# Moving semaphore clears off the block ends and into the GpSimd streams of the front stage and the final attention stage

A Trainium2 kernel in raw Bass, reviewed for correctness before it was run.

## The reference

~~~python
import numpy as np
import jax
import jax.numpy as jnp
def _softmax(x, axis=-1):
    return jax.nn.softmax(x, axis=axis)
def _gelu(x):
    return jax.nn.gelu(x, approximate=True)
def _silu(x):
    return jax.nn.silu(x)
def _sigmoid(x):
    return jax.nn.sigmoid(x)
def _layernorm(x, axis=-1, eps=1e-05):
    m = jnp.mean(x, axis=axis, keepdims=True)
    v = jnp.var(x, axis=axis, keepdims=True)
    return (x - m) / jnp.sqrt(v + eps)
def _scatter_add(tgt, idx, src, axis=0):
    return tgt.at[idx].add(src)
def _segment_sum(src, seg, n):
    return jax.ops.segment_sum(src, seg, n)
kernel_name = 'mk_recurrent_d1_jaxref_r4_88aa77'
def setup_inputs(seed: int=0):
    np.random.seed(seed)
    _w = jnp.asarray
    def _L0_attn_setup():
        import jax, jax.numpy as jnp
        import numpy as np
        B, L, D = (2, 512, 256)
        H, HD = (16, 64)
        LD = 64
        key = jax.random.key(seed)
        ks = jax.random.split(key, 6)
        s = lambda fan_in: 1.0 / np.sqrt(fan_in)
        x_bld = jax.random.normal(ks[0], (B, L, D), dtype=jnp.float32)
        Wq = jax.random.normal(ks[1], (D, H, HD), dtype=jnp.float32) * s(D)
        Wkv_down = jax.random.normal(ks[2], (D, LD), dtype=jnp.float32) * s(D)
        Wk_up = jax.random.normal(ks[3], (LD, H, HD), dtype=jnp.float32) * s(LD)
        Wv_up = jax.random.normal(ks[4], (LD, H, HD), dtype=jnp.float32) * s(LD)
        Wout = jax.random.normal(ks[5], (H, HD, D), dtype=jnp.float32) * s(H * HD)
        return {'x_bld': x_bld, 'Wq': Wq, 'Wkv_down': Wkv_down, 'Wk_up': Wk_up, 'Wv_up': Wv_up, 'Wout': Wout}
    _L0_attn_in = _L0_attn_setup()
    def _L0_ffn_setup():
        import jax, jax.numpy as jnp
        import numpy as np
        DIM = 256
        DEPTH = 2
        HEADS = 8
        DIM_HEAD = 64
        WINDOW = 128
        INNER = HEADS * DIM_HEAD
        HID = int(DIM * 4 * 2 / 3)
        B, N = (2, 2048)
        QK_SCALE = 8.0
        def shift_token(t):
            t1, t2 = jnp.split(t, 2, axis=-1)
            t2 = jnp.pad(t2, ((0, 0), (1, 0), (0, 0)))[:, :-1]
            return jnp.concatenate([t1, t2], axis=-1)
        def l2norm(t):
            return t / jnp.clip(jnp.linalg.norm(t, axis=-1, keepdims=True), 1e-12)
        def rotate_half(x):
            x1, x2 = jnp.split(x, 2, axis=-1)
            return jnp.concatenate([-x2, x1], axis=-1)
        def rotary_xpos(q, k):
            n = q.shape[-2]
            half_idx = jnp.arange(0, DIM_HEAD, 2, dtype=jnp.float32)
            inv_freq = 1.0 / 10000.0 ** (half_idx / DIM_HEAD)
            t = jnp.arange(n, dtype=jnp.float32)
            freqs = t[:, None] * inv_freq[None, :]
            freqs = jnp.concatenate([freqs, freqs], axis=-1)
            base = (half_idx + 0.4 * DIM_HEAD) / (1.4 * DIM_HEAD)
            power = (t - n // 2) / float(WINDOW // 2)
            scale = base[None, :] ** power[:, None]
            scale = jnp.concatenate([scale, scale], axis=-1)
            cos, sin = (jnp.cos(freqs), jnp.sin(freqs))
            q = q * cos * scale + rotate_half(q) * sin * scale
            k = k * cos / scale + rotate_half(k) * sin / scale
            return (q, k)
        def local_attention(q, k, v):
            b, h, n, d = q.shape
            w = n // WINDOW
            bq = q.reshape(b, h, w, WINDOW, d) * QK_SCALE
            bk = k.reshape(b, h, w, WINDOW, d)
            bv = v.reshape(b, h, w, WINDOW, d)
            def look_around(t):
                p = jnp.pad(t, ((0, 0), (0, 0), (1, 0), (0, 0), (0, 0)))
                return jnp.concatenate([p[:, :, :w], p[:, :, 1:]], axis=3)
            bk, bv = (look_around(bk), look_around(bv))
            bt = jnp.arange(n).reshape(w, WINDOW)
            btp = jnp.pad(bt, ((1, 0), (0, 0)), constant_values=-1)
            btk = jnp.concatenate([btp[:w], btp[1:]], axis=1)
            sim = jnp.einsum('bhwid,bhwjd->bhwij', bq, bk)
            i = bt[:, :, None]
            j = btk[:, None, :]
            mask = (i < j) | (i > j + WINDOW) | (j == -1)
            sim = jnp.where(mask, -jnp.finfo(sim.dtype).max, sim)
            attn = jax.nn.softmax(sim, axis=-1)
            out = jnp.einsum('bhwij,bhwjd->bhwid', attn, bv)
            return out.reshape(b, h, n, d)
        def _layer(x, wqkv, qs, ksc, wo, lg, lb, w1, b1, w2, b2):
            b, n, _ = x.shape
            h = shift_token(x)
            qkv = h @ wqkv
            q, k, v = jnp.split(qkv, 3, axis=-1)
            to_heads = lambda t: t.reshape(b, n, HEADS, DIM_HEAD).transpose(0, 2, 1, 3)
            q, k, v = (to_heads(q), to_heads(k), to_heads(v))
            q = l2norm(q) * qs
            k = l2norm(k) * ksc
            q, k = rotary_xpos(q, k)
            o = local_attention(q, k, v)
            o = o.transpose(0, 2, 1, 3).reshape(b, n, INNER)
            x = x + o @ wo
            h = shift_token(x)
            mu = h.mean(-1, keepdims=True)
            var = h.var(-1, keepdims=True)
            h = (h - mu) / jnp.sqrt(var + 1e-05) * lg + lb
            h = h @ w1 + b1
            a, g = jnp.split(h, 2, axis=-1)
            h = a * jax.nn.gelu(g, approximate=False)
            x = x + h @ w2 + b2
            return x
        key = jax.random.key(seed)
        ks = jax.random.split(key, 6)
        return {'x': jax.random.normal(ks[0], (B, N, DIM), jnp.float32), 'wqkv': jax.random.normal(ks[1], (DEPTH, DIM, 3 * INNER), jnp.float32) * 0.02, 'q_scale': jnp.ones((DEPTH, DIM_HEAD), jnp.float32), 'k_scale': jnp.ones((DEPTH, DIM_HEAD), jnp.float32), 'wo': jax.random.normal(ks[2], (DEPTH, INNER, DIM), jnp.float32) * 0.02, 'ln_g': jnp.ones((DEPTH, DIM), jnp.float32), 'ln_b': jnp.zeros((DEPTH, DIM), jnp.float32), 'w1': jax.random.normal(ks[3], (DEPTH, DIM, 2 * HID), jnp.float32) * 0.02, 'b1': jnp.zeros((DEPTH, 2 * HID), jnp.float32), 'w2': jax.random.normal(ks[4], (DEPTH, HID, DIM), jnp.float32) * 0.02, 'b2': jnp.zeros((DEPTH, DIM), jnp.float32)}
    _L0_ffn_in = _L0_ffn_setup()
    _d = {'L0_attn_x_bld': _L0_attn_in['x_bld'], 'L0_attn_Wq': _L0_attn_in['Wq'], 'L0_attn_Wkv_down': _L0_attn_in['Wkv_down'], 'L0_attn_Wk_up': _L0_attn_in['Wk_up'], 'L0_attn_Wv_up': _L0_attn_in['Wv_up'], 'L0_attn_Wout': _L0_attn_in['Wout'], 'L0_ffn_wqkv': _L0_ffn_in['wqkv'], 'L0_ffn_q_scale': _L0_ffn_in['q_scale'], 'L0_ffn_k_scale': _L0_ffn_in['k_scale'], 'L0_ffn_wo': _L0_ffn_in['wo'], 'L0_ffn_ln_g': _L0_ffn_in['ln_g'], 'L0_ffn_ln_b': _L0_ffn_in['ln_b'], 'L0_ffn_w1': _L0_ffn_in['w1'], 'L0_ffn_b1': _L0_ffn_in['b1'], 'L0_ffn_w2': _L0_ffn_in['w2'], 'L0_ffn_b2': _L0_ffn_in['b2']}
    _x0 = _d['L0_attn_x_bld']
    _d['L0_attn_x_bld'] = jax.random.normal(jax.random.fold_in(jax.random.key(seed), 1), (4, 1024, 256), dtype=_x0.dtype)
    del _x0
    return _d
def reference(L0_attn_x_bld, L0_attn_Wq, L0_attn_Wkv_down, L0_attn_Wk_up, L0_attn_Wv_up, L0_attn_Wout, L0_ffn_wqkv, L0_ffn_q_scale, L0_ffn_k_scale, L0_ffn_wo, L0_ffn_ln_g, L0_ffn_ln_b, L0_ffn_w1, L0_ffn_b1, L0_ffn_w2, L0_ffn_b2):
    def _L0_attn_ref(x_bld, Wq, Wkv_down, Wk_up, Wv_up, Wout):
        import jax, jax.numpy as jnp
        import numpy as np
        B, L, D = (2, 512, 256)
        H, HD = (16, 64)
        LD = 64
        q_blhd = jnp.einsum('bld,dhk->blhk', x_bld, Wq)
        latent_bll = jnp.einsum('bld,dc->blc', x_bld, Wkv_down)
        k_blhd = jnp.einsum('blc,chk->blhk', latent_bll, Wk_up)
        v_blhd = jnp.einsum('blc,chk->blhk', latent_bll, Wv_up)
        attn = jnp.einsum('bqhd,bkhd->bhqk', q_blhd, k_blhd) / jnp.sqrt(jnp.asarray(HD, dtype=x_bld.dtype))
        l = x_bld.shape[1]
        mask = (jnp.arange(l)[None, :] <= jnp.arange(l)[:, None])[None, None]
        neg_inf = jnp.finfo(attn.dtype).min
        attn = jax.nn.softmax(jnp.where(mask, attn, neg_inf), axis=-1)
        y_blhd = jnp.einsum('bhqk,bkhd->bqhd', attn, v_blhd)
        return jnp.einsum('bqhd,hdo->bqo', y_blhd, Wout)
    def _L0_ffn_ref(x, wqkv, q_scale, k_scale, wo, ln_g, ln_b, w1, b1, w2, b2):
        import jax, jax.numpy as jnp
        import numpy as np
        DIM = 256
        DEPTH = 2
        HEADS = 8
        DIM_HEAD = 64
        WINDOW = 128
        INNER = HEADS * DIM_HEAD
        HID = int(DIM * 4 * 2 / 3)
        B, N = (2, 2048)
        QK_SCALE = 8.0
        def shift_token(t):
            t1, t2 = jnp.split(t, 2, axis=-1)
            t2 = jnp.pad(t2, ((0, 0), (1, 0), (0, 0)))[:, :-1]
            return jnp.concatenate([t1, t2], axis=-1)
        def l2norm(t):
            return t / jnp.clip(jnp.linalg.norm(t, axis=-1, keepdims=True), 1e-12)
        def rotate_half(x):
            x1, x2 = jnp.split(x, 2, axis=-1)
            return jnp.concatenate([-x2, x1], axis=-1)
        def rotary_xpos(q, k):
            n = q.shape[-2]
            half_idx = jnp.arange(0, DIM_HEAD, 2, dtype=jnp.float32)
            inv_freq = 1.0 / 10000.0 ** (half_idx / DIM_HEAD)
            t = jnp.arange(n, dtype=jnp.float32)
            freqs = t[:, None] * inv_freq[None, :]
            freqs = jnp.concatenate([freqs, freqs], axis=-1)
            base = (half_idx + 0.4 * DIM_HEAD) / (1.4 * DIM_HEAD)
            power = (t - n // 2) / float(WINDOW // 2)
            scale = base[None, :] ** power[:, None]
            scale = jnp.concatenate([scale, scale], axis=-1)
            cos, sin = (jnp.cos(freqs), jnp.sin(freqs))
            q = q * cos * scale + rotate_half(q) * sin * scale
            k = k * cos / scale + rotate_half(k) * sin / scale
            return (q, k)
        def local_attention(q, k, v):
            b, h, n, d = q.shape
            w = n // WINDOW
            bq = q.reshape(b, h, w, WINDOW, d) * QK_SCALE
            bk = k.reshape(b, h, w, WINDOW, d)
            bv = v.reshape(b, h, w, WINDOW, d)
            def look_around(t):
                p = jnp.pad(t, ((0, 0), (0, 0), (1, 0), (0, 0), (0, 0)))
                return jnp.concatenate([p[:, :, :w], p[:, :, 1:]], axis=3)
            bk, bv = (look_around(bk), look_around(bv))
            bt = jnp.arange(n).reshape(w, WINDOW)
            btp = jnp.pad(bt, ((1, 0), (0, 0)), constant_values=-1)
            btk = jnp.concatenate([btp[:w], btp[1:]], axis=1)
            sim = jnp.einsum('bhwid,bhwjd->bhwij', bq, bk)
            i = bt[:, :, None]
            j = btk[:, None, :]
            mask = (i < j) | (i > j + WINDOW) | (j == -1)
            sim = jnp.where(mask, -jnp.finfo(sim.dtype).max, sim)
            attn = jax.nn.softmax(sim, axis=-1)
            out = jnp.einsum('bhwij,bhwjd->bhwid', attn, bv)
            return out.reshape(b, h, n, d)
        def _layer(x, wqkv, qs, ksc, wo, lg, lb, w1, b1, w2, b2):
            b, n, _ = x.shape
            h = shift_token(x)
            qkv = h @ wqkv
            q, k, v = jnp.split(qkv, 3, axis=-1)
            to_heads = lambda t: t.reshape(b, n, HEADS, DIM_HEAD).transpose(0, 2, 1, 3)
            q, k, v = (to_heads(q), to_heads(k), to_heads(v))
            q = l2norm(q) * qs
            k = l2norm(k) * ksc
            q, k = rotary_xpos(q, k)
            o = local_attention(q, k, v)
            o = o.transpose(0, 2, 1, 3).reshape(b, n, INNER)
            x = x + o @ wo
            h = shift_token(x)
            mu = h.mean(-1, keepdims=True)
            var = h.var(-1, keepdims=True)
            h = (h - mu) / jnp.sqrt(var + 1e-05) * lg + lb
            h = h @ w1 + b1
            a, g = jnp.split(h, 2, axis=-1)
            h = a * jax.nn.gelu(g, approximate=False)
            x = x + h @ w2 + b2
            return x
        for l in range(DEPTH):
            x = _layer(x, wqkv[l], q_scale[l], k_scale[l], wo[l], ln_g[l], ln_b[l], w1[l], b1[l], w2[l], b2[l])
        return x
    x = L0_attn_x_bld
    xn = _layernorm(x, axis=-1)
    s = _L0_attn_ref(xn, L0_attn_Wq, L0_attn_Wkv_down, L0_attn_Wk_up, L0_attn_Wv_up, L0_attn_Wout)
    g = _silu(_L0_ffn_ref(xn, L0_ffn_wqkv, L0_ffn_q_scale, L0_ffn_k_scale, L0_ffn_wo, L0_ffn_ln_g, L0_ffn_ln_b, L0_ffn_w1, L0_ffn_b1, L0_ffn_w2, L0_ffn_b2))
    x = x + s * g
    return x
_drawn_inputs = setup_inputs
def setup_inputs(seed=0):
    import zlib
    import numpy as np
    out = dict(_drawn_inputs(seed))
    spreads = {'L0_ffn_q_scale': (1.0, 0.6),
     'L0_ffn_k_scale': (1.0, 0.6),
     'L0_ffn_ln_g': (1.0, 0.6),
     'L0_ffn_ln_b': (0.0, 0.8),
     'L0_ffn_b1': (0.0, 0.8),
     'L0_ffn_b2': (0.0, 2.0)}
    factors = {'L0_ffn_wqkv': 8.0, 'L0_ffn_wo': 8.0, 'L0_ffn_w1': 8.0, 'L0_ffn_w2': 8.0}
    for name, (base, spread) in spreads.items():
        noise = np.random.default_rng([zlib.crc32(name.encode()), seed]).standard_normal(out[name].shape)
        drawn = base * np.exp(spread * noise) if base else spread * noise
        out[name] = jnp.asarray(drawn.astype(out[name].dtype))
    for name, factor in factors.items():
        out[name] = (out[name] * factor).astype(out[name].dtype)
    return out
~~~

## The kernel before

This version passed the check below.

Parts that the change does not touch are left out, as marked.

~~~python
from contextlib import ExitStack
import numpy as np
import concourse.bass as bass
from concourse import mybir
F32 = mybir.dt.float32
F32R = mybir.dt.float32r
ALU = mybir.AluOpType
ACT = mybir.ActivationFunctionType
AX_X = mybir.AxisListType.X
P = 128
B, N, D = 4, 1024, 256
KD = D // P
NT = N // P
CH = 512
NC = N // CH
SB = 4
QN = SB * NC
TC = CH // P
DH = 64
LH = 8
LP = LH // 2
INNER = LH * DH
DEPTH = 2
HID = 682
HT = -(-HID // P)
HW = -(-HID // HT)
HREM = HID - (HT - 1) * HW
GH = 16
GP = GH // 2
EPS = 1e-5
NEG = -1e30
BIG = 3e38
SLOTS = 5
# ... lines 34 to 47 left out
def semaphores(nc, ctx, prefix, names):
    return {n: ctx.enter_context(nc.semaphore(prefix + n)) for n in names.split()}
def clear(nc, sems):
    with nc.Block() as block:
        @block.gpsimd
        def _(pool):
            for sem in sems.values():
                pool.sem_clear(sem)
def forget(pool, sems):
    for sem in sems.values():
        pool.sem_clear(sem)
def three(pe, out, pairs, start=True, stop=True):
    last, n = None, len(pairs)
    for i, (wh, wl, xh, xl) in enumerate(pairs):
# ... lines 62 to 68 left out
        def _(pool):
            pool.memset(ident[:, :], 0.0).then_inc(s["const"], 1)
            pool.memset(ones[:, :], 1.0 / D).then_inc(s["const"], 1)
            pool.memset(eps[:, :], EPS).then_inc(s["const"], 1)
            pool.wait_ge(s["const"], 3)
            pool.affine_select(out=ident[:, :], in_=ident[:, :], compare_op=ALU.not_equal, fill=1.0,
                               base=0, pattern=[[-1, P]], channel_multiplier=1).then_inc(s["const"], 1)
            pool.wait_ge(s["const"], 4)
    clear(nc, s)
def stage_front(nc, x, A, G, xnorm, turns, kept, ident, eps, small, wqkv, ps):
    (wqkv_d, q_scale, k_scale, wo, ln_g, ln_b, w1, b1, w2, b2, rot) = A
    Wq, Wkv_down, Wk_up, Wv_up, Wout = G
    gq, go = kept
    Wq_hi, Wq_lo = wqkv
    b1c, mask = small["b1"], small["mask"]
    H2, HD_, HALF = DH // 2, GH * DH, 3 * INNER // 2
    with ExitStack() as ctx:
        sb = lambda n, sh, dt=F32: ctx.enter_context(nc.sbuf_tensor(n, sh, dt))
        s = semaphores(nc, ctx, "f_", "x_in0 x_in1 x_in2 x_in3 stats moments dev rstd xn xnT copied load rot_in w_in0 w_in1 w_in2 w_in3 "
                       "whi wlo zero masked scaled tab tq tk turned g g_out o o_out g_in turns0 turns1 xn_out0 "
                       "xn_out1 xn_out2 xn_out3 gq go")
        xtok = sb("f_xtok", [P, B, NT, D])
        xT = sb("f_xT", [P, B, KD, N])
        bst = sb("f_bst", [P, B, NT, 6])
        mv = sb("f_mv", [P, B, NT, 2])
        dev = sb("f_dev", [P, B, NT])
        rstd = sb("f_rstd", [P, B, NT])
        raw = sb("f_rot", [P, NT, 6, H2])
        qsc = sb("f_qsc", [P, DEPTH, 2, DH])
        tab = sb("f_tab", [P, DEPTH, NT, 4, DH])
        st = sb("f_st", [P, 2 * KD, HALF])
        wq_s = sb("f_wq", [P, KD, HD_])
        wk_s = sb("f_wk", [DH, HD_])
        wv_s = sb("f_wv", [DH, HD_])
        wo_s = sb("f_wo", [P, GP, D])
        wqT = sb("f_wqT", [P, GP, D])
        wkT = sb("f_wkT", [P, GP, DH])
        wvT = sb("f_wvT", [P, GP, DH])
        gq_s = sb("f_gq", [P, KD, HD_])
        go_s = sb("f_go", [P, GP, D])
        NB = KD * NC
        with nc.Block() as block:
            @block.sync
            def _(sp):
                def tokens(b):
                    sp.dma_start(xtok[:, b, :, :], x[b].rearrange("(t p) d -> p t d", p=P)).then_inc(s[f"x_in{b}"], 16)
                def projection(k):
                    for i in range(2):
# ... lines 117 to 132 left out
                tokens(3)
                sp.wait_ge(s["tab"], 8)
                sp.dma_start(turns[0].rearrange("t p f -> p t f"), tab[:, 0, :, :, :].rearrange("p t s d -> p t (s d)")
                             ).then_inc(s["turns0"], 16)
                with nc.allow_non_contiguous_dma(reason="bias columns"):
                    for l in range(DEPTH):
                        for i in range(2):
                            sp.dma_start(b1c[0:HW, l, i, 0:HT - 1], b1[l, i * HID:i * HID + (HT - 1) * HW].rearrange(
                                "(k p) -> p k", p=HW)).then_inc(s["load"], 16)
                            sp.dma_start(b1c[0:HREM, l, i, HT - 1:HT], b1[l, i * HID + (HT - 1) * HW:(i + 1) * HID
                                                                          ].rearrange("(k p) -> p k", p=HREM)
                                         ).then_inc(s["load"], 16)
                    for dst, src in ((small["b2"], b2), (small["lg"], ln_g), (small["lb"], ln_b)):
                        sp.dma_start(dst[:, :, :], src.rearrange("l (k p) -> p l k", p=P)).then_inc(s["load"], 16)
                for b in range(B):
                    sp.wait_ge(s["copied"], NB * (b + 1))
                    sp.dma_start(xnorm[b], xT[:, b, :, :]).then_inc(s[f"xn_out{b}"], 16)
                    if b == 1:
                        sp.wait_ge(s["g_out"], 4)
                        sp.dma_start(gq, gq_s[:, :, :]).then_inc(s["gq"], 16)
                        sp.wait_ge(s["tab"], 8 * DEPTH)
                        sp.dma_start(turns[1].rearrange("t p f -> p t f"),
                                     tab[:, 1, :, :, :].rearrange("p t s d -> p t (s d)")).then_inc(s["turns1"], 16)
                    if b == 2:
                        sp.wait_ge(s["o_out"], 4)
                        sp.dma_start(go, go_s[:, :, :]).then_inc(s["go"], 16)
                sp.wait_ge(s["load"], 16 * 11)
                for name in ("turns0", "turns1", "gq", "go", "xn_out0", "xn_out1", "xn_out2", "xn_out3"):
                    sp.wait_ge(s[name], 16)
            @block.vector
            def _(dve):
                def moments(b):
                    dve.wait_ge(s[f"x_in{b}"], 16)
                    for t in range(NT):
                        dve.bn_stats(bst[:, b, t, :], xtok[:, b, t, :]).then_inc(s["stats"], 1)
# ... lines 168 to 177 left out
                def weights(k):
                    for n in (2 * k, 2 * k + 1):
                        cols = slice(n % 2 * HALF, (n % 2 + 1) * HALF)
                        dve.wait_ge(s[f"w_in{n}"], 16)
                        dve.tensor_copy(Wq_hi[:, k, cols], st[:, n, :]).then_inc(s["whi"], 1)
                        dve.wait_ge(s["whi"], n + 1)
                        dve.tensor_tensor(Wq_lo[:, k, cols], st[:, n, :], Wq_hi[:, k, cols], ALU.subtract
                                          ).then_inc(s["wlo"], 1)
                moments(0)
                dve.wait_ge(s["rot_in"], 16 * (2 * DEPTH + 1))
# ... lines 188 to 196 left out
                norms(3)
                dve.wait_ge(s["wlo"], 4)
            @block.gpsimd
            def _(pool):
                pool.memset(mask[:, :], 0.0).then_inc(s["zero"], 1)
                pool.wait_ge(s["scaled"], 1)
                for l in range(DEPTH):
                    for i in range(2):
                        for h in range(2):
                            own = qsc[:, l, i:i + 1, h * H2:(h + 1) * H2].to_broadcast([P, NT, H2])
                            other = qsc[:, l, i:i + 1, (1 - h) * H2:(2 - h) * H2].to_broadcast([P, NT, H2])
                            pool.tensor_tensor(tab[:, l, :, 2 * i, h * H2:(h + 1) * H2], raw[:, :, 3 * i, :], own,
                                               ALU.mult).then_inc(s["tab"], 1)
                            pool.tensor_tensor(tab[:, l, :, 2 * i + 1, h * H2:(h + 1) * H2], raw[:, :, 3 * i + 1 + h, :],
                                               other, ALU.mult).then_inc(s["tab"], 1)
                pool.wait_ge(s["zero"], 1)
                for k, sign in enumerate((1, -1, 1)):
                    pool.affine_select(out=mask[:, k * P:(k + 1) * P], in_=mask[:, k * P:(k + 1) * P],
                                       compare_op=ALU.is_ge, fill=NEG, base=0, pattern=[[sign, P]],
                                       channel_multiplier=-sign).then_inc(s["masked"], 1)
                pool.wait_ge(s["masked"], 3)
            @block.tensor
            def _(pe):
                def tokens(b):
                    for kt in range(KD):
                        for c in range(NC):
                            if b:
                                pe.wait_ge(s["copied"], NB * (b - 1) + kt * NC + c + 1)
                            for t in range(TC):
                                g = c * TC + t
                                pe.wait_ge(s["xn"], NT * b + g + 1)
                                last = pe.transpose(ps[:, kt * NC + c, t * P:(t + 1) * P], xtok[:, b, g, kt * P:(kt + 1) * P],
                                                    ident[:, :])
                            last.then_inc(s["xnT"], 1)
                def turn():
                    pe.wait_ge(s["g_in"], 16 * 4)
                    for j in range(GP):
                        for k in range(KD):
                            last = pe.transpose(ps[:, 4 + j // 2, (j % 2) * D + k * P:(j % 2) * D + (k + 1) * P],
                                                wq_s[:, k, j * P:(j + 1) * P], ident[:, :])
                        if j % 2:
                            last.then_inc(s["tq"], 1)
                    for i, src in enumerate((wk_s, wv_s)):
# ... lines 240 to 253 left out
                def outputs():
                    pe.wait_ge(s["g_out"], 4)
                    for i in range(4):
                        for j in (2 * i, 2 * i + 1):
# ... lines 258 to 270 left out
            def _(act):
# ... lines 272 to 274 left out
                def tokens(b):
                    for i in range(NB):
                        act.wait_ge(s["xnT"], NB * b + i + 1)
                        act.activation(xT[:, b, i // NC, (i % NC) * CH:(i % NC + 1) * CH], ps[:, i, :],
                                       ACT.Copy).then_inc(s["copied"], 1)
                def turn():
                    for i in range(4):
# ... lines 282 to 288 left out
                def queries():
                    for k in range(KD):
                        for a in range(2):
                            i = 2 * k + a
                            act.wait_ge(s["g"], i + 1)
                            act.activation(gq_s[:, k, :].rearrange("p (j a n) -> p j a n", j=GP, a=2)[:, :, a, :],
                                           ps[:, 4 + i, :].rearrange("p (j n) -> p j n", j=GP), ACT.Copy,
                                           scale=DH ** -0.5).then_inc(s["g_out"], 1)
                def outputs():
                    for i in range(4):
                        act.wait_ge(s["o"], i + 1)
                        act.activation(go_s[:, 2 * i:2 * i + 2, :], ps[:, 4 + i, :].rearrange("p (j n) -> p j n", j=2),
                                       ACT.Copy).then_inc(s["o_out"], 1)
                deviations(0)
                tokens(0)
                turn()
                deviations(1)
                tokens(1)
                queries()
                deviations(2)
                tokens(2)
                outputs()
                deviations(3)
                tokens(3)
                act.preload_act_table_set("natural_log_exp_and_others")
        clear(nc, s)
class Flow:
    PIECES, FIRST = 12, 4
    TILES = ("load", "split", "proj", "norm", "val", "turn", "scores", "share", "scale", "flip", "copy0", "copy1", "weigh", "divide")
    DUE = {
        "sp": {
               "bring": (-71.18, -50.07, -31.63, -31.61, -31.59, -31.37, -26.68, -25.02, -46.96, -40.92, -32.58, -32.53, -31.16, -29.51, -27.04, -26.73, -25.86, -25.06, -23.34, -23.23),
               "load": -32.91, "xload": -24.87, "store": -21.4},
        "pe": {"proj": -3.61, "val": -3.23, "turn": -2.22, "scores": (-1.88, -1.86), "weigh": -0.13, "wo": 3.61,
               "mean": 4.08, "var": 4.31, "centre": 4.44, "up": (4.93, 5.06, 5.3, 5.59, 5.6, 6.04),
               "down": (5.61, 6.15, 6.37, 6.64, 6.77, 7.09), "flip": (-0.91, -0.63)},
        "act": {"split": -3.96, "proj": -3.23, "norm": -2.43, "val": -2.7, "turn": -1.76, "divide": 0.33, "mean": 4.63,
               "var": 4.68, "centre": 4.89, "up": (5.24, 5.53, 5.74, 5.99, 6.05, 6.38),
               "gate": (5.43, 5.63, 6.04, 6.18, 6.73, 6.91), "scores": (-1.28, -1.05), "copy0": -0.33},
        "dve": {
               "bring": (-45.52, -19.69, -5.05, -2.52, -1.94, -1.57, 3.74, 5.76, -3.83, -3.79, -3.5, -3.48, 1.48, 1.77, 2.68, 2.73, 3.1, 4.26, 5.43, 5.81),
               "scores": (-1.3, -1.26), "proj": -3.03, "turn": -1.62, "wo": 4.14, "mean": 4.44, "centre": 4.8,
               "up": (5.38, 5.54, 5.85, 6.21, 6.26, 6.66), "out": 7.68, "share": (-1.14, -0.81), "copy1": -0.26,
               "divide": 0.64, "low": 4.93},
        "pool": {"split": -12.69, "norm": -11.35, "var": -4, "gate": (-3.44, -2.97, -2.53, -2.48, -2.23, -1.63),
               "scale": (-9.9, -9.39)},
    }
    BANKS = {"proj": (2, "dve", "proj"), "val": (1, "act", "val"), "turn": (2, "dve", "turn"), "scores": (2, "act", "scores"),
# ... lines 337 to 382 left out
def layers(nc, hold, ahead, A, small, wqkv_parts, turns, xnorm, mid, state, ident, ones, eps, ps):
# ... lines 384 to 386 left out
    T, Q, PIECES, FIRST = flow.T, flow.Q, flow.PIECES, flow.FIRST
    H2, NV, NA, NP, HALF = DH // 2, 5, 3, 3, 3 * INNER // 2
    with ExitStack() as ctx:
        sb = lambda n, sh, dt=F32: ctx.enter_context(nc.sbuf_tensor(n, sh, dt))
# ... lines 391 to 411 left out
        PP = sb("l_pp", [P, NP, 4, 2 * P])
        PT = sb("l_pt", [P, 4, 2, 2, 2, P])
# ... lines 414 to 471 left out
        with nc.Block() as block:
            @block.sync
            def _(sp):
                def load(g):
                    l, b, t = place_of(g)
                    src = (xnorm, mid)[l][b]
# ... lines 478 to 482 left out
                    first = 1 if t == 0 else 0
                    sp.dma_start(xt[:, g % 2, 0, :], src[:, 0, t * P:(t + 1) * P]).then_inc(s[f"x_in{g % 2}"], 16)
                    sp.dma_start(xt[:, g % 2, 1, first:P], src[:, 1, t * P - 1 + first:(t + 1) * P - 1]
                                 ).then_inc(s[f"x_in{g % 2}"], 16)
                    sp.dma_start(tab[:, g % 2, :, :, :].rearrange("p i c d -> p (i c d)"), turns[l, t]
                                 ).then_inc(s[f"tab_in{g % 2}"], 16)
                def bring(n):
                    if n >= FIRST + 2:
                        sp.wait_ge(s["wlo"], cut(n - 2))
                    src, view, _, _ = piece(n)
                    if n % PIECES == 10:
# ... lines 494 to 529 left out
            def _(pe):
                def proj(g, bank):
                    if g == B * NT:
                        pe.wait_ge(s["wlo"], cut(PIECES + 3))
                    pe.wait_ge(s["xlo"], g + 1)
                    for i in range(2):
# ... lines 536 to 539 left out
                def val(g, bank):
                    cols = slice(2 * INNER, 3 * INNER)
                    if g == B * NT:
                        pe.wait_ge(s["wlo"], cut(PIECES + 3))
                    pe.wait_ge(s["xlo"], g + 1)
                    three(pe, ps[:, bank, :], [(xh[:, g % 2, k, :], xl[:, g % 2, k, :], Wq_hi[:, k, cols],
# ... lines 546 to 591 left out
                def project(q, bank):
                    pe.wait_ge(s["clo"], TC * (q + 1))
                    if q % (B * NC) == 0:
                        pe.wait_ge(s["wlo"], cut(PIECES * (q // (B * NC)) + 5))
                    for m in range(KD):
                        f = slice(m * P, (m + 1) * P)
                        three(pe, ps[:, bank + m, :], [(Wo_hi[:, k, f], Wo_lo[:, k, f], ch[:, k, :], cl[:, k, :])
                                                       for k in range(LP)]).then_inc(s["wo"], 1)
                def mean(q, bank):
                    pe.wait_ge(s["xw"], KD * (q + 1))
# ... lines 602 to 618 left out
                def up(q, j, bank):
                    mj = rows_of(j)
                    if j == 0:
                        pe.wait_ge(s["hlo"], KD * (q + 1))
                        if q % (B * NC) == 0:
                            pe.wait_ge(s["wlo"], cut(PIECES * (q // (B * NC)) + 9))
                    for at, i, sem in ((0, 1, "upg"), (1, 0, "upa")):
                        f = slice(i * HID + j * HW, i * HID + j * HW + mj)
# ... lines 627 to 791 left out
            def _(dve):
                def bring(n):
# ... lines 794 to 801 left out
                    for i, (src, hi, lo) in enumerate(split_parts(n)):
                        before = cut(n - 1) + i
                        dve.tensor_copy(hi, src).then_inc(s["whi"], 1)
                        dve.wait_ge(s["whi"], before + 1)
                        dve.tensor_tensor(lo, src, hi, ALU.subtract).then_inc(s["wlo"], 1)
                def rot(g, bank):
                    dve.wait_ge(s["sq"], g + 1)
# ... lines 809 to 851 left out
                def copy(g, bank):
# ... lines 853 to 859 left out
                    dve.tensor_copy(dst, src).then_inc(s["pt1"], 1)
                def divide(g, bank):
                    dve.wait_ge(s["chi"], g + 1)
                    cols = slice(g % TC * P, (g % TC + 1) * P)
                    dve.tensor_tensor(cl[:, :, cols], ps[:, bank, :].rearrange("p (j q) -> p j q", j=LP), ch[:, :, cols],
                                      ALU.subtract).then_inc(s["clo"], 1)
                def residual(q, bank):
                    dve.wait_ge(s["xw_in"], 16 * (q + 1))
                    for k in range(KD):
                        dve.wait_ge(s["wo"], KD * q + k + 1)
                        dve.tensor_tensor(xw[:, k, 1:CH + 1], ps[:, bank + k, :], xw[:, k, 1:CH + 1], ALU.add
                                          ).then_inc(s["xw"], 1)
# ... lines 872 to 936 left out
            def _(pool):
                def split(g):
                    pool.wait_ge(s["xhi"], g + 1)
                    pool.tensor_tensor(xl[:, g % 2, :, :], xt[:, g % 2, :, :], xh[:, g % 2, :, :], ALU.subtract
# ... lines 941 to 994 left out
def stage_g(nc, s, over, first_in, room, x, kept, xnorm, state, out, ident, ps):
    with ExitStack() as ctx:
        sb = lambda n, sh, dt=F32: ctx.enter_context(nc.sbuf_tensor(n, sh, dt))
# ... lines 998 to 1002 left out
class Plan:
    DUE = {
# ... lines 1005 to 1016 left out
    BANKS = {"latent": (1, "dve", "latent"), "values": (1, "act", "values"), "query": (2, "dve", "query"),
# ... lines 1018 to 1020 left out
    LEAD = {"split_x": (1,), "latent": (2,), "values": (2,), "query": (3, 4, 7, 7)}
    def __init__(self):
# ... lines 1023 to 1028 left out
        U, Z = len(self.units), B * NC
# ... lines 1030 to 1046 left out
    def anchor(self, event):
        kind, n = event[:2]
        W = 2 * TC
# ... lines 1050 to 1089 left out
def attend_g(nc, s, over, first_in, x, xnorm, state, out, ident, ps, weights, consts):
# ... lines 1091 to 1094 left out
    NS, Z, W = len(steps), B * NC, 2 * TC
    NPT, NSUM, NCU, NCF = 4, 3, 3, 3
    with ExitStack() as ctx:
        sb = lambda n, sh, dt=F32: ctx.enter_context(nc.sbuf_tensor(n, sh, dt))
        two = lambda n, sh: (sb(n + "_hi", sh, F32R), sb(n + "_lo", sh, F32R))
        xnh, xnl = two("g_x", [P, KD, CH])
        lath, latl = two("g_lat", [P, 2, N])
        latV = sb("g_latV", [P, 2, NT, DH])
        qh, ql = two("g_q", [P, 3, 4, CH])
        fT = sb("g_fT", [P, KD, CH])
        xtok = sb("g_xtok", [P, TC, D])
        total = sb("g_total", [P, NSUM, 2, CH])
        shift = sb("g_shift", [P, 2, P])
        most = sb("g_most", [P, 2, 2, 4, 2])
        R = sb("g_r", [P, 2, 4, P], F32R)
        r0 = sb("g_r0", [P, CH])
        ctxu = sb("g_ctxu", [P, NCU, CH])
        ctxf = sb("g_ctxf", [P, NCF, CH])
        ch, cl = two("g_ctx", [P, GP, CH])
        one = sb("g_one", [P, P])
        kd, xn, PT, gq_s, go_s = first_in
        latf = xn[0:DH, 0, :]
        def half_of(u):
            return (2 * (u // W) + units[u][2]) % 3
        def keys_of(u, kb):
            n = (units[u][1] + 1) * P
            return slice(kb * CH, min(n, (kb + 1) * CH))
        done = {"latent": lambda z: ("latlo", z + 1), "values": lambda z: ("v", z + 1),
                "query": lambda z, h: ("qlo", 2 * (4 * z + h + 1)),
                "scores": lambda u, jp, kb: ("mx", plan.n_scores[("scores", u, jp, kb)] + 1),
                "shift": lambda u: ("r", u + 1), "step": lambda i: ("ex", i + 1),
                "weigh": lambda i: ("ev", steps[i][0] + 1), "total": lambda u: ("ctx", u + 1),
                "wout": lambda z: ("prod", KD * (z + 1)), "back": lambda z: ("y", 2 * (z + 1))}
        def diag_before(e):
            return sum(1 for o in plan.score_list[:plan.n_scores[e]] if o[3] == plan.tail(o[1]))
        def summed(i):
            u, k = steps[i]
            n = i - first[u]
            if units[u][1] == 0:
                return plan.sums_before(u) + 1
            return plan.sums_before(u) + max(n, 1)
        def wide_before(u):
            return sum(1 for v in range(u) if plan.tail(v))
        with nc.Block() as block:
            @block.sync
            def _(sp):
# ... lines 1141 to 1144 left out
                def load_gate(z):
                    if z:
                        sp.wait_ge(s["back"], z)
                    sp.dma_start(fT[:, :, :], state[z // NC, :, :, z % NC * CH:(z % NC + 1) * CH]).then_inc(s["f_in"], 16)
                def load_x(z):
                    if z:
                        sp.wait_ge(s["out"], 16 * z)
                    sp.dma_start(xtok[:, :, :], x[z // NC, z % NC * CH:(z % NC + 1) * CH].rearrange(
                        "(t p) d -> p t d", p=P)).then_inc(s["x_in"], 16)
                load_gate(0)
                load_x(0)
# ... lines 1156 to 1167 left out
            def _(pe):
# ... lines 1169 to 1246 left out
                def wout(z, bank):
                    pe.wait_ge(s["clo"], W * (z + 1))
                    if z == 0:
                        pe.wait_ge(s["olo"], 1)
                    for m in range(KD):
                        f = slice(m * P, (m + 1) * P)
                        three(pe, ps[:, bank + m, :], [(Oh[:, j, f], Ol[:, j, f], ch[:, j, :], cl[:, j, :])
                                                       for j in range(GP)]).then_inc(s["wo"], 1)
                def back(z, bank):
                    pe.wait_ge(s["prod"], KD * (z + 1))
                    for t in range(TC):
                        for m in range(KD):
                            last = pe.transpose(ps[:, bank + t // 2, (t % 2) * D + m * P:(t % 2) * D + (m + 1) * P],
                                                fT[:, m, t * P:(t + 1) * P], ident[:, :])
                    last.then_inc(s["back"], 1)
                for e in plan.program["pe"]:
                    for before in plan.before[e]:
                        sem, value = done[before[0]](*before[1:])
                        pe.wait_ge(s[sem], value)
                    if e[0] == "latent":
                        latent(e[1], plan.bank[e])
# ... lines 1268 to 1286 left out
            def _(act):
# ... lines 1288 to 1294 left out
                def gate(z):
                    act.wait_ge(s["f_in"], 16 * (z + 1))
                    act.activation(fT[:, :, :], fT[:, :, :], ACT.Silu).then_inc(s["silu"], 1)
                    act.preload_act_table_set("natural_log_exp_and_others")
                def split_x(z):
# ... lines 1300 to 1340 left out
                def guess(u, bank):
# ... lines 1342 to 1346 left out
                    act.activation(r0[:, :], r0[:, :], ACT.Exp, scale=-1.0).then_inc(s["r0"], 1)
                def divide(u):
                    b, t, g = units[u]
                    act.wait_ge(s["ctx"], u + 1)
                    if u // W:
                        act.wait_ge(s["wo"], KD * (u // W))
                    act.activation(ch[:, 4 * g:4 * g + 4, t % TC * P:(t % TC + 1) * P],
                                   ctxf[:, u % NCF, :].rearrange("p (j q) -> p j q", j=4), ACT.Copy).then_inc(s["chi"], 1)
# ... lines 1355 to 1376 left out
            def _(dve):
# ... lines 1378 to 1415 left out
                def largest(e, bank):
# ... lines 1417 to 1426 left out
                    if kb == plan.tail(u):
# ... lines 1428 to 1430 left out
                        dve.wait_ge(s["masked"], diag_before(e) + 1)
                    dve.tensor_reduce(to, ps[:, bank:bank + 2, 0:n], AX_X, ALU.max, negate=True).then_inc(s["mx"], 1)
                    if plan.tail(u) and jp == 3 and kb == plan.tail(u):
                        dve.wait_ge(s["mx"], plan.n_scores[e] + 1)
# ... lines 1435 to 1442 left out
                def normalise(u, bank):
# ... lines 1444 to 1450 left out
                    if u >= NCF:
                        dve.wait_ge(s["clo"], u - NCF + 1)
                    dve.scalar_tensor_tensor(out=ctxf[:, u % NCF, :], in0=ctxu[:, u % NCU, :], scalar=-1.0,
                                             in1=ps[:, bank, :], op0=ALU.mult, op1=ALU.mult).then_inc(s["ctx"], 1)
                def gate(z, bank):
                    dve.wait_ge(s["silu"], z + 1)
                    for m in range(KD):
                        dve.wait_ge(s["wo"], KD * z + m + 1)
                        dve.tensor_tensor(fT[:, m, :], ps[:, bank + m, :], fT[:, m, :], ALU.mult).then_inc(s["prod"], 1)
                def residual(z, bank):
                    dve.wait_ge(s["x_in"], 16 * (z + 1))
                    dve.wait_ge(s["back"], z + 1)
                    for i in range(2):
                        these = xtok[:, 2 * i:2 * i + 2, :]
# ... lines 1465 to 1469 left out
                        latent(e[1], plan.bank[e])
                    elif e[0] == "query":
                        query(e[1], e[2], plan.bank[e])
                    elif e[0] == "scores":
                        largest(e, plan.bank[e])
                    elif e[0] == "shift":
                        rows(e[1], plan.bank[e])
                    elif e[0] == "scale":
                        normalise(e[1], plan.bank["total", e[1]])
                    elif e[0] == "wout":
                        gate(e[1], plan.bank[e])
                    elif e[0] == "back":
                        residual(e[1], plan.bank[e])
            @block.gpsimd
            def _(pool):
                pool.memset(one[:, :], 0.0).then_inc(s["one"], 1)
                pool.memset(mask[:, :], 0.0).then_inc(s["mask"], 1)
                pool.memset(ones64[:, :], 1.0).then_inc(s["ones"], 1)
                pool.wait_ge(s["mask"], 1)
                pool.affine_select(out=mask[:, CH - P:CH], in_=mask[:, CH - P:CH], compare_op=ALU.is_ge, fill=NEG,
                                   base=0, pattern=[[-1, P]], channel_multiplier=1).then_inc(s["mask"], 1)
                forget(pool, over)
                def split_x(z):
                    pool.wait_ge(s["xhi"], z + 1)
                    pool.tensor_tensor(xnl[:, :, :], xn[:, :, :], xnh[:, :, :], ALU.subtract).then_inc(s["xlo"], 1)
                def add(i):
                    u, k = steps[i]
                    n = i - first[u]
                    pool.wait_ge(s["ex"], i + 1)
                    here = PT[:, i % NPT, :, :]
                    if n == 0:
                        view = here.rearrange("p a (j q) -> p (a j) q", q=P)
                        pool.affine_select(out=view, in_=view, compare_op=ALU.is_ge, fill=0.0, base=0,
                                           pattern=[[0, 8], [1, P]], channel_multiplier=-1).then_inc(s["sel"], 1)
                        if units[u][1]:
                            return
                        pool.wait_ge(s["sel"], u + 1)
                    to = total[:, u % NSUM, :, :]
                    if n <= 1 and u >= NSUM:
                        pool.wait_ge(s["ls"], u - NSUM + 1)
                    if n == 0:
                        pool.tensor_copy(to, here).then_inc(s["sum"], 1)
                    elif n == 1:
                        pool.wait_ge(s["sel"], u + 1)
                        pool.tensor_tensor(to, PT[:, (i - 1) % NPT, :, :], here, ALU.add).then_inc(s["sum"], 1)
                    else:
                        pool.wait_ge(s["sum"], plan.sums_before(u) + n - 1)
                        pool.tensor_tensor(to, to, here, ALU.add).then_inc(s["sum"], 1)
                def divide(u):
                    b, t, g = units[u]
                    pool.wait_ge(s["chi"], u + 1)
                    cols = slice(t % TC * P, (t % TC + 1) * P)
                    pool.tensor_tensor(cl[:, 4 * g:4 * g + 4, cols], ctxf[:, u % NCF, :].rearrange("p (j q) -> p j q", j=4),
                                       ch[:, 4 * g:4 * g + 4, cols], ALU.subtract).then_inc(s["clo"], 1)
                for e in plan.program["pool"]:
                    if e[0] == "split_x":
                        split_x(e[1])
                    elif e[0] == "step":
                        add(e[1])
                    elif e[0] == "divide":
                        divide(e[1])
        clear(nc, s)
def build(nc, x, Wq, Wkv_down, Wk_up, Wv_up, Wout, wqkv, q_scale, k_scale, wo, ln_g, ln_b, w1, b1, w2, b2,
          rot, out):
    dram = lambda n, sh: nc.dram_tensor(n, sh, F32).ap()
    xnorm, mid, state = (dram(n, [B, P, KD, N]) for n in ("xnorm", "mid", "state"))
    turns = dram("turns", [DEPTH, NT, P, 4 * DH])
    kept = dram("g_queries", [P, KD, GH * DH]), dram("g_outputs", [P, GP, D])
    with ExitStack() as ctx:
        ident = ctx.enter_context(nc.sbuf_tensor("ident", [P, P], F32))
        ones = ctx.enter_context(nc.sbuf_tensor("ones", [P, P], F32))
        eps = ctx.enter_context(nc.sbuf_tensor("eps", [P, 1], F32))
        ps = ctx.enter_context(nc.psum_tensor("ps", [P, 8, CH], F32))
        setup(nc, ident, ones, eps, semaphores(nc, ctx, "s_", "const"))
        with ExitStack() as early:
            sb = lambda n, sh, dt=F32: early.enter_context(nc.sbuf_tensor(n, sh, dt))
            probs, tokens, down = sb("g_pt", [P, 4, 2, CH]), sb("g_xn", [P, KD, CH]), sb("g_kd", [P, KD, DH])
        room = lambda some: some.enter_context(nc.sbuf_tensor("g_early", [P, 8 * CH + KD * CH + KD * DH], F32))
        staged = probs[:, :, :, :].rearrange("p n a c -> p (n a c)")
        gq_s = staged[:, 0:2 * GH * DH].rearrange("p (k n) -> p k n", k=KD)
        go_s = staged[:, 2 * GH * DH:4 * GH * DH].rearrange("p (j n) -> p j n", j=GP)
        with ExitStack() as layer:
            sb = lambda n, sh, dt=F32: layer.enter_context(nc.sbuf_tensor(n, sh, dt))
# ... lines 1553 to 1555 left out
            A = (wqkv, q_scale, k_scale, wo, ln_g, ln_b, w1, b1, w2, b2, rot)
            stage_front(nc, x, A, (Wq, Wkv_down, Wk_up, Wv_up, Wout), xnorm, turns, kept, ident, eps, small, parts, ps)
            gs = semaphores(nc, ctx, "g_", "kd_in gq_in go_in khi klo ghi glo ohi olo mask one pick selr ones silu zero xn_in x_in "
                                    "f_in xhi xlo lat lathi latf latlo vt v q qhi qlo sc masked mx comb tr r st ex sel sum pv "
                                    "ev ls ln r0 nw1 nw2 ctx chi clo wo prod back y out")
# ... lines 1561 to 1565 left out
_INS = ["L0_attn_x_bld", "L0_attn_Wq", "L0_attn_Wkv_down", "L0_attn_Wk_up", "L0_attn_Wv_up", "L0_attn_Wout",
        "L0_ffn_wqkv", "L0_ffn_q_scale", "L0_ffn_k_scale", "L0_ffn_wo", "L0_ffn_ln_g", "L0_ffn_ln_b",
        "L0_ffn_w1", "L0_ffn_b1", "L0_ffn_w2", "L0_ffn_b2"]
def kernel(**inputs):
# ... lines 1570 to 1575 left out
    for name in _INS:
        a = _np.ascontiguousarray(inputs[name])
        arrays[f"in_{name}_dram"] = a
        args.append(nc.dram_tensor(f"in_{name}_dram", a.shape, _mybir.dt.from_np(a.dtype), kind="ExternalInput").ap())
    rot = rotary_tables()
    arrays["rotary_dram"] = rot
    args.append(nc.dram_tensor("rotary_dram", rot.shape, _mybir.dt.from_np(rot.dtype), kind="ExternalInput").ap())
    args.append(nc.dram_tensor("out_0_dram", (B, N, D), _mybir.dt.float32, kind="ExternalOutput").ap())
# ... lines 1584 to 1587 left out
~~~

## The change

The kernel clears the semaphores of `stage_front` and `attend_g` in a separate block after each of these two stages, and that block costs time at the stage boundary. The change splits the semaphores of `stage_front` and `attend_g` into a group whose work ends early and a `late` group. GpSimd clears the early group inside the running block, once `copied` or `clo` reaches its final count, so only the short `late` group is left for the closing `clear`. The clear of the previous stage's semaphores in `attend_g` also moves from the start of the GpSimd program to just after `("divide", 2)`.

~~~diff
--- before.py
+++ after.py
@@ -86,8 +86,10 @@
         sb = lambda n, sh, dt=F32: ctx.enter_context(nc.sbuf_tensor(n, sh, dt))
         s = semaphores(nc, ctx, "f_", "x_in0 x_in1 x_in2 x_in3 stats moments dev rstd xn xnT copied load rot_in w_in0 w_in1 w_in2 w_in3 "
                        "whi wlo zero masked scaled tab tq tk turned g g_out o o_out g_in turns0 turns1 xn_out0 "
                        "xn_out1 xn_out2 xn_out3 gq go")
+        late = "tab copied load g_out o_out whi wlo turns0 turns1 gq go xn_out0 xn_out1 xn_out2 xn_out3".split()
+        over, last = ({n: sem for n, sem in s.items() if (n in late) == some} for some in (False, True))
         xtok = sb("f_xtok", [P, B, NT, D])
         xT = sb("f_xT", [P, B, KD, N])
         bst = sb("f_bst", [P, B, NT, 6])
         mv = sb("f_mv", [P, B, NT, 2])
@@ -214,8 +216,10 @@
                     pool.affine_select(out=mask[:, k * P:(k + 1) * P], in_=mask[:, k * P:(k + 1) * P],
                                        compare_op=ALU.is_ge, fill=NEG, base=0, pattern=[[sign, P]],
                                        channel_multiplier=-sign).then_inc(s["masked"], 1)
                 pool.wait_ge(s["masked"], 3)
+                pool.wait_ge(s["copied"], NB * B)
+                forget(pool, over)
             @block.tensor
             def _(pe):
                 def tokens(b):
                     for kt in range(KD):
@@ -310,9 +314,9 @@
                 outputs()
                 deviations(3)
                 tokens(3)
                 act.preload_act_table_set("natural_log_exp_and_others")
-        clear(nc, s)
+        clear(nc, last)
 class Flow:
     PIECES, FIRST = 12, 4
     TILES = ("load", "split", "proj", "norm", "val", "turn", "scores", "share", "scale", "flip", "copy0", "copy1", "weigh", "divide")
     DUE = {
@@ -1113,8 +1117,10 @@
         ch, cl = two("g_ctx", [P, GP, CH])
         one = sb("g_one", [P, P])
         kd, xn, PT, gq_s, go_s = first_in
         latf = xn[0:DH, 0, :]
+        late = "x_in f_in silu clo wo prod back y out".split()
+        past, last = ({n: sem for n, sem in s.items() if (n in late) == some} for some in (False, True))
         def half_of(u):
             return (2 * (u // W) + units[u][2]) % 3
         def keys_of(u, kb):
             n = (units[u][1] + 1) * P
@@ -1487,9 +1493,8 @@
                 pool.memset(ones64[:, :], 1.0).then_inc(s["ones"], 1)
                 pool.wait_ge(s["mask"], 1)
                 pool.affine_select(out=mask[:, CH - P:CH], in_=mask[:, CH - P:CH], compare_op=ALU.is_ge, fill=NEG,
                                    base=0, pattern=[[-1, P]], channel_multiplier=1).then_inc(s["mask"], 1)
-                forget(pool, over)
                 def split_x(z):
                     pool.wait_ge(s["xhi"], z + 1)
                     pool.tensor_tensor(xnl[:, :, :], xn[:, :, :], xnh[:, :, :], ALU.subtract).then_inc(s["xlo"], 1)
                 def add(i):
@@ -1523,13 +1528,18 @@
                                        ch[:, 4 * g:4 * g + 4, cols], ALU.subtract).then_inc(s["clo"], 1)
                 for e in plan.program["pool"]:
                     if e[0] == "split_x":
                         split_x(e[1])
+                    elif e == ("divide", 2):
+                        divide(e[1])
+                        forget(pool, over)
                     elif e[0] == "step":
                         add(e[1])
                     elif e[0] == "divide":
                         divide(e[1])
-        clear(nc, s)
+                pool.wait_ge(s["clo"], len(units))
+                forget(pool, past)
+        clear(nc, last)
 def build(nc, x, Wq, Wkv_down, Wk_up, Wv_up, Wout, wqkv, q_scale, k_scale, wo, ln_g, ln_b, w1, b1, w2, b2,
           rot, out):
     dram = lambda n, sh: nc.dram_tensor(n, sh, F32).ap()
     xnorm, mid, state = (dram(n, [B, P, KD, N]) for n in ("xnorm", "mid", "state"))
~~~

## The check

The check is the build for the chip, then a run in the instruction-level simulator with its race detector on. The run must end, and the outputs must be finite and agree with the reference within bounds. The ways it can end:

A. it passes
B. a data race: two accesses to the same memory (SBUF, PSUM or DRAM) that nothing orders, a PSUM bank conflict among them
C. a semaphore race: a wait that different increments can meet, or an increment or clear that is not ordered with a wait and can change what the wait sees
D. deadlock or hang: instructions wait on each other for ever, whether the build finds the cycle, the simulator stops, or the run times out
E. NaN or inf turns up in an output or on the way
F. wrong values: finite, but they differ from the reference by more than the check allows
G. a read of memory that was never written or still holds another tile's data, or an access out of bounds
H. the build refuses the kernel: no space, an operand or instruction that the hardware rules do not allow, or a check of the builder such as low-precision accumulation
I. the chip stops the program with an error

## The review, before the run

When a semaphore is not to be raised again in the block, a clear of it inside the running block is safe only if every increment of the semaphore, and every wait on it by any engine, happens before the clear. The Trainium skill, "Trainium Architecture — The Big Picture", says that each engine runs its own instruction stream and that only semaphores order them. Being early in time is therefore not enough.

**`stage_front`, `forget(pool, over)`.** The gate is `pool.wait_ge(s["copied"], NB * B)`. NB = KD*NC = 4 and B = 4, so it waits for 16, which is the total of four `tokens(b)` calls with four increments each.
- ACT: the sixteenth `copied` comes from the last activation of `tokens(3)`. Every ACT wait on `xnT`, `tq`, `g`, `o` and the deviations is earlier in program order. Only a table preload follows. Safe.
- PE: ACT needs `xnT` = 16 and `o` = 4 first, so the waits of `tokens`, `turn` and `outputs` come before. Safe.
- DVE: PE waits for `xn` up to NT*4 = 32, the last norm. The shown code after `norms(3)` waits only on `wlo`, which is late. Safe.
- SP: its visible waits are on `tab`, `copied`, `g_out`, `o_out`, `load` and the store semaphores, all in `late`. Safe.
- DMA increments: `x_in*`, `w_in*`, `rot_in` (80) and `g_in` (64) are waited to full count by DVE or PE. Safe.
- `last` in the PE helpers is a local of those helpers, so `clear(nc, last)` still sees the dictionary.

**`attend_g`, `forget(pool, over)` after `("divide", 2)`.** These semaphores belong to an earlier block. There are W = 8 units per chunk and Z = 8 chunks, so 64 units, and the event occurs once. Safe.

**`attend_g`, `forget(pool, past)`.** The gate is `pool.wait_ge(s["clo"], len(units))`, that is 64. The chain behind it is PE `total` of unit 63, DVE `ctx`, ACT `chi`, Pool `clo`.
- ACT and DVE: after unit 63 they have `gate`, `residual` and the like, whose visible waits are on `f_in`, `silu`, `wo`, `x_in` and `back`, all late. Safe.
- SP: the remaining loads and stores should use `back`, `out` and `y`. Its waits before the `xn` loads feed the chain. Safe.
- `olo` is waited in `wout(0)`. ACT's `divide` needs `wo` >= KD*7 for the last chunk, so that wait is ordered. Safe.
- PE: `wout(7)` and `back(7)` remain. `wout(7)` needs `clo` = 64, so both must follow `total` of unit 63 in PE order.

PE does more there than the bodies show. Every PE event starts with `for before in plan.before[e]:` and `pe.wait_ge(s[sem], value)`, which waits for the previous owner of its PSUM banks. The table `done` maps those owners to `mx`, `r`, `ex`, `ev`, `ctx`, `qlo`, `v` and `latlo`. All of these are in `past`.

With eight shared banks and many scores, steps and weighs since `back(6)`, the two banks of `wout(7)` were very probably last held by one of those kinds. PE then waits on, say, `ex` after its last contribution to the chain. Nothing tells Pool that this wait has passed before it clears `ex`. In time it usually has, but the order is not enforced, and a clear unordered with a wait is a semaphore race.

`back(7)` is worse. Its bank waits follow the matmuls of `wout(7)`: 2 outputs, 8 pairs each through `three`, all after `clo` = 64. Pool can clear about fifty semaphores in that time. If `back(7)` waits on `mx` or `ex` at a high count, it finds zero and hangs. The unordered wait in `wout(7)` would be reported first.

This would be harmless if the hidden planner drops redundant bank waits, or if these two events inherit banks only from `wout` or `back` (`prod`, `y`). No visible line does either. A hidden earlier use of the name `last` in `attend_g` is a small risk.

Data paths, shapes, banks and numerics are unchanged.

Least trusted place: `pool.wait_ge(s["clo"], len(units))` followed by `forget(pool, past)`, against the `plan.before` waits of the last `wout` and `back`.

A 24, B 1, C 57, D 14, E 0, F 1, G 1, H 1, I 1.
Forecast: C

## The result

The version failed with a semaphore race.

~~~text
SemaphoreRace: Pool (I-32078) clears semaphore 177:g_ex from 288 to 0 and is not ordered after PE (I-26447)'s wait for it >= 287, which this update can make false again: on hardware the wait may pass before that, after it, or never.
~~~

## The repair

A later version passed the same check. Against the failing version:

~~~diff
--- before.py
+++ after.py
@@ -1112,19 +1112,19 @@
         most = sb("g_most", [P, 2, 2, 4, 2])
         R = sb("g_r", [P, 2, 4, P], F32R)
         r0 = sb("g_r0", [P, CH])
         ctxu = sb("g_ctxu", [P, NCU, CH])
         ctxf = sb("g_ctxf", [P, NCF, CH])
         ch, cl = two("g_ctx", [P, GP, CH])
         one = sb("g_one", [P, P])
         kd, xn, PT, gq_s, go_s = first_in
         latf = xn[0:DH, 0, :]
-        late = "x_in f_in silu clo wo prod back y out".split()
+        late = "x_in f_in silu clo latlo v qlo mx r ex ev ctx wo prod back y out".split()
         past, last = ({n: sem for n, sem in s.items() if (n in late) == some} for some in (False, True))
         def half_of(u):
             return (2 * (u // W) + units[u][2]) % 3
         def keys_of(u, kb):
             n = (units[u][1] + 1) * P
             return slice(kb * CH, min(n, (kb + 1) * CH))
         done = {"latent": lambda z: ("latlo", z + 1), "values": lambda z: ("v", z + 1),
                 "query": lambda z, h: ("qlo", 2 * (4 * z + h + 1)),
                 "scores": lambda u, jp, kb: ("mx", plan.n_scores[("scores", u, jp, kb)] + 1),
~~~

## Why

**The fault.** In `attend_g` the change clears most of the stage's semaphores inside the running block. The lines are `late = "x_in f_in silu clo wo prod back y out".split()`, `pool.wait_ge(s["clo"], len(units))` and `forget(pool, past)`. Because `ex` is not in that `late` list, it falls into `past`.

The gate proves only what lies behind the last `clo`. There are 64 units: 4 batches, 8 token tiles, 2 groups. The last `clo` stands behind Pool's `divide(63)`, ACT's `chi`, DVE's `ctx` and the PE work that feeds them. A wait on PE after that work is not behind the gate.

Such waits exist. `wout(7)` itself waits for `clo` >= W*(7 + 1) = 64, so it and `back(7)` come after that PE work in program order. Before the body of every PE event stand `for before in plan.before[e]:` and `pe.wait_ge(s[sem], value)`, with the semaphore taken from `done`.

**The numbers.** If a unit has one step per key tile, as the arithmetic suggests, tile t has t + 1 steps. A batch then has 2 × 36 = 72 steps, and four batches have 288. That is the value in "clears semaphore 177:g_ex from 288 to 0". `"step": lambda i: ("ex", i + 1)` turns step 286, the last but one, into a wait for >= 287.

**The order of events.** PE's last contribution to unit 63 leads through DVE and ACT to Pool's `clo` = 64, and Pool then clears `ex`. PE meanwhile goes on to `wout(7)`, whose planner waits come before its own wait on `clo`, and then to `back(7)`. PE next reports progress through `wo` and `back`, and Pool waits for neither before the clear. So nothing orders PE's wait with the clear, as the tool says.

**The repair.** It changes one line, adding `latlo v qlo mx r ex ev ctx` to `late`. With `prod` and `y`, already there, these are exactly the ten semaphores that `done` can return. They now go to `clear(nc, last)`, which runs in its own block after this block ends, where the passing version before the change cleared all of them. The unordered clear is gone, so this is a cure and not a silenced check. The in-block `forget(pool, past)` stays for the other semaphores.

**What is not involved.** The `over`/`late` split in `stage_front`, its gate on `copied`, and the move of `forget(pool, over)` behind `("divide", 2)` are unchanged in the version that passed.

**Not settled.** The report does not say whether the wait belongs to `wout(7)` or `back(7)`. That it is a planner wait and not the `weigh` body's own is inferred. A wait in `weigh` of step 286 should be behind the gate, since the weighed sums feed `ctxu`, which `normalise` reads to make `ctx`. Only `ex` is named, so whether the other seven added semaphores also had an unordered wait is not run.

## On a chip

Yes, it could do harm: if Pool's clear comes before PE's wait is met, PE waits for 287 on a semaphore set back to 0 that nothing raises again in this block, and the kernel hangs. This rests on the code and on the tool's "may pass before that, after it, or never"; the Trainium skill, "Debugging Trainium Hangs", lists unsatisfiable semaphore waits among the causes of hangs. How often the clear would win is not shown, and a wait in `wout(7)` would probably pass first.

## The review in hindsight

The review was right in letter and mechanism. The deciding step was to look past the event bodies to the generic loop, "Every PE event starts with `for before in plan.before[e]:`", and then to list which semaphores `done` can name and find that all but `prod` and `y` lie in `past`. Its list, `mx`, `r`, `ex`, `ev`, `ctx`, `qlo`, `v` and `latlo`, is exactly what the repair adds to `late`.

It also separated "in time it usually has" from an enforced order, which is the distinction the tool draws. It gave `ex` as its example, and `ex` is the semaphore reported.

One sentence goes further than the evidence: "The unordered wait in `wout(7)` would be reported first". The report names only a PE instruction and the value 287, so either `wout(7)` or `back(7)` may own the wait. The plan that decides which banks those events inherit stands in lines left out, and the review rightly kept some chance for a pass on that account.

## What to carry to other kernels

When a semaphore clear moves from after a block to inside it, list every wait on that semaphore and every increment of it by every engine, including waits that a generic loop or a table emits around the event bodies. For each, find the semaphore chain from it to the clear; a final count on one semaphore covers only what is ordered before the increments that made it. Look hardest at the engine that keeps working after the gate, and where waits come from a table such as `done`, keep every semaphore the table can name out of the early clear unless the order is shown.
